# A change to a kernel

A Trainium2 kernel in raw Bass. Each change is traced through the code before it is run; then its result is given, and at the end why.

## The inputs

From the reference program:

~~~python
kernel_name = 'mk_dlrm_tower_d1_rec_r8_1f33e9'
~~~

The reference program's inputs, by name, type and shape:

~~~text
dense_ctx: float32 [512, 16]
ids: int32 [512, 32]
tbl_0: float32 [1250, 16]
tbl_1: float32 [1250, 16]
tbl_2: float32 [1250, 16]
tbl_3: float32 [125000, 16]
tbl_4: float32 [1000, 16]
tbl_5: float32 [125000, 16]
tbl_6: float32 [1000, 16]
tbl_7: float32 [1000, 16]
tbl_8: float32 [1250, 16]
tbl_9: float32 [1000, 16]
tbl_10: float32 [1000, 16]
tbl_11: float32 [125000, 16]
tbl_12: float32 [12500, 16]
tbl_13: float32 [125000, 16]
tbl_14: float32 [1000, 16]
tbl_15: float32 [1000, 16]
tbl_16: float32 [12500, 16]
tbl_17: float32 [1250, 16]
tbl_18: float32 [1250, 16]
tbl_19: float32 [1250, 16]
tbl_20: float32 [1000, 16]
tbl_21: float32 [12500, 16]
tbl_22: float32 [12500, 16]
tbl_23: float32 [1250, 16]
tbl_24: float32 [125000, 16]
tbl_25: float32 [12500, 16]
tbl_26: float32 [125000, 16]
tbl_27: float32 [1250, 16]
tbl_28: float32 [1250, 16]
tbl_29: float32 [12500, 16]
tbl_30: float32 [1250, 16]
tbl_31: float32 [1250, 16]
W_top1: float32 [208, 512]
b_top1: float32 [512]
W_top2: float32 [512, 256]
b_top2: float32 [256]
W_top3: float32 [256, 1]
L0_rec_W0: float32 [32, 32, 64]
L0_rec_W1: float32 [32, 64, 64]
L0_rec_W2: float32 [32, 64, 64]
~~~

## The kernel

This version passes the check below. Parts that the changes do not touch are left out, as marked.

~~~python
from contextlib import ExitStack
import concourse.bass as bass
from concourse import mybir
F32 = mybir.dt.float32
I32 = mybir.dt.int32
ALU = mybir.AluOpType
ACT = mybir.ActivationFunctionType
AX_X = mybir.AxisListType.X
P = 128
BATCH, FIELDS, DIM, HID = 512, 32, 16, 64
CHUNK = 32
N = CHUNK * DIM
PAIR = 2 * N
PAIRS = BATCH // (2 * CHUNK)
STREAMS = 2
MREP = 4
HROWS = P // MREP
TILES = FIELDS // MREP
HHALF = HID // HROWS
L0TILES = FIELDS // 2 // MREP
# ... lines 21 to 28 stand in the diff
HALVES = [b for b, block in enumerate(BLOCKS) if block[2] == N]
def stream(b):
    return BLOCKS[b][0] % STREAMS
def by_field(b):
    return int(BLOCKS[b][0] >= NARROW_PAIRS)
def scratch_copies(b):
    return 1 if b in DIRECT or by_field(b) else 2
def blocks_before(b):
    return [a for a in range(b) if BLOCKS[a][0] == BLOCKS[b][0] - STREAMS]
def turn(b):
    return sum(1 for a in range(b) if stream(a) == stream(b))
BEGUN = [(0, 0), (1, 0), (0, 1), (2, 0), (0, 2), (1, 1), (0, 3), (1, 2), (2, 1), (2, 2), (1, 3), (0, 4), (0, 5),
# ... lines 41 to 46 stand in the diff
HALF = [(2, 0), (1, 2), (2, 2), (1, 3), (2, 4), (1, 7), (2, 7)]
POOL_TILES = {(1, 0): 0, (2, 0): 0, (1, 1): 1, (2, 1): 0, (1, 2): 0, (2, 2): 0, (1, 3): 0, (2, 3): 3, (1, 4): 1,
    (1, 5): 5, (2, 4): 3, (2, 5): 4, (1, 6): 4, (1, 7): 3, (2, 6): 4, (2, 7): 5, (1, 8): 6, (1, 9): 4, (2, 8): 3,
    (2, 9): 6}
FIRST_GATHERS = 21
# ... lines 52 to 66 left out
VTILES = 9
WARMING = 0
PRING = 4
FRING = 3
RRING = 3
GRING = 4
IN_FLIGHT = 3
# ... lines 74 to 80 stand in the diff
DIRECT_FACTORS = [(OWN, 0), (1, 2), (3, ACROSS)]
def fields_order(b):
    return range(TILES) if not POOL_TILES[(1, b)] else [0, 1, 6, 2, 3, 7, 4, 5]
def first_factor(step):
    held = {0: lambda b: len(DIRECT_FACTORS) if b in DIRECT else HHALF if b in BURST else 1}
    return sum(held.get(layer, lambda b: HHALF)(b) for layer, b in BEGUN[:BEGUN.index(step)])
def apart(step):
    return step[0] == 0 and step[1] in BURST and first_factor(step) % FRING == FRING - 1
def vector_units(step):
    layer, b = step
    if layer == 0:
# ... lines 92 to 103 left out
def pool_units(step):
    layer, b = step
# ... lines 106 to 122 left out
def vector_program():
    program = []
    for step in BEGUN:
        mine = [(step, u) for u in range(len(vector_units(step)))]
        if step in INSIDE:
# ... lines 128 to 133 left out
def tensor_program():
    program = []
    for step in BEGUN:
        mine = [(step, who, u) for who, u in tensor_units(step)]
        if step in INSIDE:
            at = program.index((BEGUN[BEGUN.index(step) - 1], "v", INSIDE[step]))
            program[at:at] = mine
        else:
            program += mine
    for step, g in FACTORS:
        if (step in SPREAD or step in HALF or burst(step)) and g == 1:
            continue
        if step in SPREAD or step in HALF or spread_from_gathered(step) or burst(step):
            turns = range(L0TILES) if burst(step) else [L0TILES - 1]
            for t in turns:
                after = turn_after(step, t) if burst(step) else spread_after(step, g)
                made = VECTOR[after - 1]
                at = program.index((made[0], "v", made[1])) + 1 if after else 0
                while program[at][1] in ("spread", "wave", "turn"):
                    at += 1
# ... lines 154 to 159 stand in the diff
    return program
VECTOR = vector_program()
def vectors_to(step):
    return max(i for i, (of, _) in enumerate(VECTOR) if of == step) + 1
def source(step):
# ... lines 165 to 169 left out
def factor_entries(step, u):
    g, t, _ = vector_units(step)[u]
    if burst(step):
        return [(step, 0), (step, 1)]
    if spread_from_gathered(step):
# ... lines 175 to 187 stand in the diff
    return max(spread_free(step), VECTOR.index((step, 0)) - TURN_LEAD + t * TURN_STEP)
def spread_after(step, g):
    if spread_from_gathered(step):
        return max(factor_free((step, g)), max(0, VECTOR.index((step, 0)) - 2))
    if step in HALF:
        return max(factor_free((step, 0)), min(vectors_to(source(step)) + 1, VECTOR.index((step, 0))))
    return max(spread_free(step), min(vectors_to(source(step)) + 1, VECTOR.index((step, 0))))
TENSOR = tensor_program()
ORDER = sorted(BEGUN, key=lambda step: max(i for i, (of, who, u) in enumerate(TENSOR) if of == step and who != "join"))
POOLS = [(step, u) for step in BEGUN for u in range(len(pool_units(step)))]
POOLS_USED = [(step, u) for step, who, u in TENSOR if who == "p"]
assert VECTOR == [(step, u) for step, who, u in TENSOR if who == "v"]
assert sorted(POOLS) == sorted(POOLS_USED)
def pools_to(step):
    return max([i + 1 for i, (of, _) in enumerate(POOLS) if of == step], default=0)
def pools_used_to(step):
    return max([i + 1 for i, (of, _) in enumerate(POOLS_USED) if of == step], default=0)
# ... lines 205 to 208 left out
def places():
    at, out = 0, []
    for step, u in VECTOR:
# ... lines 212 to 214 left out
        over = [j for j, (first, tiles, _) in enumerate(out) if first < at + nt and at < first + tiles]
# ... lines 216 to 219 left out
PLANE = [entry for entry in POOLS if entry[0][0]]
PRODUCT_USED = [POOLS_USED.index(entry) + 1 for entry in PLANE]
COLUMNS = [0]
for _step, _u in VECTOR:
    COLUMNS.append(COLUMNS[-1] + vector_units(_step)[_u][2] * BLOCKS[_step[1]][2])
def sum_places():
    places, due = {}, list(ORDER)
    for i in range(len(VECTOR)):
        while due and vectors_to(due[0]) <= i + 1 and COLUMNS[i + 1] - COLUMNS[vectors_to(due[0])] >= 6 * PAIR:
# ... lines 229 to 234 stand in the diff
    for step in BEGUN:
        if step in PAIRED:
            due.append((COLUMNS[vectors_to(step)] + RELU_LAG, "fold", step, 0))
        due.append((COLUMNS[vectors_to(step)] + (JOIN_LAG if step in PAIRED else 0) + RELU_LAG, "relu", step, 0))
        for g in range(HHALF if step[0] else 0 if burst(step) else 1):
            free = COLUMNS[factor_free((step, g))]
            if spread_from_gathered(step):
                due.append((COLUMNS[spread_after(step, 0)], "own", step, 0))
            elif step in SPREAD:
                if step in COPIED and g == 1:
                    due.append((COLUMNS[spread_after(step, g)] + SPREAD_LAG, "copy", step, g))
            elif step[0]:
                if step not in HALF or g == 1:
                    due.append((max(free, COLUMNS[vectors_to(source(step))] + RELAY_LAG), "put", step, g))
            else:
                first = COLUMNS[VECTOR.index((step, 0))]
                due.append((max(free, first - OWN_LEAD), "put", step, g))
    relus = [item for item in due if item[1] in ("fold", "relu")]
    puts, late = sorted((item for item in due if item not in relus), key=lambda item: FACTORS.index(item[2:])), 0
# ... lines 254 to 260 stand in the diff
assert [step for what, step, g in SCALAR if what == "relu"] == ORDER
assert [step for what, step, g in SCALAR if what == "copy"] == COPIED
def cin_dlrm(nc, table, ids, first_row, unit, pairs, turned, across, w0a, w0b, w0c, w1, w2, wt1, bt1, wt2,
             bt2, wt3, wt1_dense, dense, out):
    with ExitStack() as ctx:
        def sb(name, shape, dt=F32):
            return ctx.enter_context(nc.sbuf_tensor(name, shape, dt))
        def ps(name, shape):
            return ctx.enter_context(nc.psum_tensor(name, shape, F32))
        def sem(name):
            return ctx.enter_context(nc.semaphore(name))
        fields_dram = [nc.dram_tensor(f"fields{b}", (2 * FIELDS, block[2]), F32).ap()
                       for b, block in enumerate(BLOCKS)]
        ids_sb = sb("ids_sb", [P, PAIRS * GATHERS], I32)
        first_sb = sb("first_sb", [P, 2], I32)
        index = sb("index", [P, PAIRS * GATHERS], I32)
        gathered = sb("gathered", [P, GRING, GATHERS, DIM])
        own = [sb(f"own{s}", [P, PAIR]) for s in range(STREAMS)]
        rotated = sb("rotated", [P, L0TILES, PAIR])
        opposite = [sb(f"opposite{s}", [P, PAIR // QUART]) for s in range(STREAMS)]
        fields = [sb(f"fields_sb{s}", [P, TILES, PAIR]) for s in range(STREAMS)]
        hidden = [sb(f"hidden{s}", [P, HHALF, PAIR]) for s in range(STREAMS)]
        relu_out = [sb(f"relu_out{n}", [P, N]) for n in range(RRING)]
        vz = sb("vz", [P, VTILES, PAIR])
        pz = sb("pz", [P, PRING, PAIR])
        oz = sb("oz", [P, PAIR // QUART])
        unit_sb = sb("unit_sb", [P, P])
        pairs_sb = sb("pairs_sb", [P, HID])
        folds = sb("folds", [P, N])
        turned_sb = sb("turned_sb", [P, L0TILES, P])
        across_sb = sb("across_sb", [P, P])
        w0c_sb = sb("w0c_sb", [P, 2, QUART, HID])
        w_sb = [sb("w0_sb", [P, L0TILES, HID]),
                sb("w1_sb", [P, HHALF * TILES, HID]), sb("w2_sb", [P, HHALF * TILES, HID])]
        feats = [sb(f"feats{layer}", [P, PAIRS, CHUNK]) for layer in range(3)]
        wt1_sb = sb("wt1_sb", [P, F_TOP1])[:, :]
# ... lines 297 to 304 stand in the diff
        w0a_sb = vz[:, 0, 0:L0TILES * HID]
# ... lines 306 to 312 stand in the diff
        ids_in = sem("ids_in")
        index_ready = sem("index_ready")
        rows_in = [sem(f"rows_in{b}") for b in range(len(BLOCKS))]
        scratch_in = [[sem(f"scratch_in{b}_{c}") for c in range(scratch_copies(b))] for b in range(len(BLOCKS))]
        own_in = [sem(f"own_in{s}") for s in range(STREAMS)]
        rotated_in = [sem(f"rotated_in{t}") for t in range(L0TILES)]
        opposite_in = [sem(f"opposite_in{s}") for s in range(STREAMS)]
        fields_in = [[sem(f"fields_in{s}_{t}") for t in range(TILES)] for s in range(STREAMS)]
        w0_in, w0_ready, w1_in, w2_in = sem("w0_in"), sem("w0_ready"), sem("w1_in"), sem("w2_in")
        unit_in = sem("unit_in")
        wave_done, own_copied = sem("wave_done"), sem("own_copied")
        top_in, stack01_in = sem("top_in"), sem("stack01_in")
        factor_put, factor_spread, hidden_copied = sem("factor_put"), sem("factor_spread"), sem("hidden_copied")
        vz_ready, vz_used = sem("vz_ready"), sem("vz_used")
        pz_ready, pz_used = sem("pz_ready"), sem("pz_used")
        folded, joined = sem("folded"), sem("joined")
        relu_done, sums_done = sem("relu_done"), sem("sums_done")
        relayed = {(step, g): sem(f"relayed{step[0]}_{step[1]}_{g}") for step in BEGUN
                   if step[0] and step not in SPREAD for g in range(HHALF) if g or step not in HALF}
# ... lines 332 to 337 stand in the diff
            return factor[FACTORS.index((step, g)) % FRING][:, :, 0:half]
        def acc_of(step, ab):
            return acc[ab * HID:(ab + 1) * HID, ORDER.index(step) % 2, 0:BLOCKS[step[1]][2] // 2]
        def relu_of(step):
            return relu_out[ORDER.index(step) % RRING][:, 0:BLOCKS[step[1]][2] // 2]
# ... lines 343 to 345 left out
        def slot_of(step, held):
            g = next(e for e, of in enumerate(DIRECT_FACTORS) if held in of)
            half = BLOCKS[step[1]][2] // 2
            at = DIRECT_FACTORS[g].index(held) * half
            return factor[FACTORS.index((step, g)) % FRING][:, :, at:at + half]
        def burst_banks(step):
            a, b = (FACTORS.index((step, g)) % FRING for g in range(2))
            return factors[:, 2 * a:2 * a + 4, :] if b == a + 1 else factors[:, :, :]
        def burst_bank(step, q):
            return factors[:, 2 * sorted(FACTORS.index((step, g)) % FRING for g in range(2))[q // 2] + q % 2, :]
        def quarter_rows(b):
            pair, _, _, first, rows = BLOCKS[b]
            return gathered[:, pair % GRING, first:first + rows, :].rearrange("p b d -> p (b d)")
# ... lines 359 to 365 left out
            return b not in DIRECT and b - 1 not in DIRECT and BLOCKS[b - 1][0] == BLOCKS[b][0]
        def relayed_halves(step):
            return [1] if step in HALF else range(HHALF)
        def pools_read(step):
# ... lines 370 to 380 stand in the diff
            sp.dma_start(ids_sb[:, :], ids).then_inc(ids_in, 16)
            sp.dma_start(first_sb[:, :], first_row).then_inc(ids_in, 16)
            sp.dma_start(unit_sb[:, :], unit).then_inc(unit_in, 16)
            sp.dma_start(turned_sb[:, :, :], turned).then_inc(unit_in, 16)
# ... lines 385 to 391 left out
            sp.dma_start(wt3_sb[:, :], wt3).then_inc(top_in, 16)
            sp.dma_start(bt1_sb[:, :], bt1).then_inc(top_in, 16)
            sp.dma_start(bt2_sb[:, :], bt2).then_inc(top_in, 16)
            def scratch(b):
                pair, _, _, first, rows = BLOCKS[b]
                sp.wait_ge(rows_in[b], 16 * rows)
# ... lines 398 to 409 left out
            def layer0_operands(b):
# ... lines 411 to 413 left out
                for a in blocks_before(b):
                    sp.wait_ge(vz_ready, vectors_to((0, a)))
# ... lines 416 to 433 left out
                if b - 1 not in DIRECT + BURST:
                    sp.wait_ge(vz_ready, vectors_to((0, b - 1)))
# ... lines 436 to 443 left out
            def field_tiles(b):
                _, col, cols, _, _ = BLOCKS[b]
                span, s = fields_dram[b], stream(b)
                for a in blocks_before(b):
                    sp.wait_ge(vz_ready, vectors_to((2, a)))
# ... lines 449 to 453 left out
                for k, t in enumerate(order):
                    each = bass.AP(span.tensor, span.offset + MREP * t * cols,
                                   [[0, HROWS], [cols, MREP], [1, cols]])
                    if b in HALVES and stream(b - 1) == s:
                        sp.wait_ge(fields_in[s][t], landed(b - 1))
                    if k >= flying:
                        sp.wait_ge(fields_in[s][order[k - flying]], landed(b))
                    sp.dma_start(fields[s][:, t, col:col + cols], each).then_inc(fields_in[s][t], 16)
            def top_weights():
# ... lines 463 to 491 stand in the diff
                pair, j = divmod(i, GATHERS)
                b, first = next((b, first) for b, (of, _, _, first, rows) in enumerate(BLOCKS)
                                if of == pair and first <= j < first + rows)
                pool.wait_ge(rows_in[b], 16 * (j - first + 1))
            def gather(i):
                pair, j = divmod(i, GATHERS)
                b = next(b for b, (of, _, _, first, rows) in enumerate(BLOCKS)
                         if of == pair and first <= j < first + rows)
                if j == 0 and pair >= GRING:
                    before = max(a for a in range(len(BLOCKS)) if BLOCKS[a][0] == pair - GRING)
                    for a in range(before):
                        if BLOCKS[a][0] == pair - GRING:
                            pool.wait_ge(vz_ready, vectors_to((0, a)))
# ... lines 505 to 509 left out
                    if before in DIRECT + BURST:
                        pool.wait_ge(vz_ready, vectors_to((0, before)))
# ... lines 512 to 522 left out
                nc.gpsimd.indirect_dma_start(
                    gathered[:, pair % GRING, j, :], None, table,
                    bass.IndirectOffsetOnAxis(ap=index[:, i:i + 1], axis=0)).then_inc(rows_in[b], 16)
# ... lines 526 to 571 left out
        def _(dve):
# ... lines 573 to 575 left out
            def product(i):
                step, u = VECTOR[i]
                layer, b = step
# ... lines 579 to 603 left out
                nc.vector.tensor_tensor(vz[:, at:at + nt, 0:cols].rearrange("p t (a n) -> p t a n", n=half),
                                        src[:, t:t + nt, col:col + cols].rearrange("p t (a n) -> p t a n", n=half),
                                        factor_of(step, g)[:, None, :, :].broadcast_to([P, nt, 2, half]),
                                        ALU.mult).then_inc(vz_ready, 1)
            def direct_product(step, t, nt, at):
# ... lines 609 to 611 left out
                if t == ACROSS:
                    nc.vector.tensor_tensor(vz[:, at, 0:quarter], quarter_rows(step[1]),
                                            slot_of(step, t)[:, 0, 0:quarter], ALU.mult).then_inc(vz_ready, 1)
# ... lines 615 to 617 left out
                if nt == 1:
                    nc.vector.tensor_tensor(vz[:, at, 0:cols].rearrange("p (a n) -> p a n", n=half), whole,
                                            slot_of(step, t), ALU.mult).then_inc(vz_ready, 1)
                    return
                both = factor[FACTORS.index((step, 1)) % FRING][:, :, :].rearrange("p a (t n) -> p t a n", t=2)
                nc.vector.tensor_tensor(vz[:, at:at + nt, 0:cols].rearrange("p t (a n) -> p t a n", n=half),
                                        whole[:, None, :, :].broadcast_to([P, nt, 2, half]), both,
                                        ALU.mult).then_inc(vz_ready, 1)
            def burst_product(step, t, nt, at):
# ... lines 627 to 631 left out
                made = vz[:, at:at + nt, 0:cols]
                if apart(step):
                    by = burst_banks(step).rearrange("p (a q) x -> p a q x", q=2)[:, ::2, :, t * quarter:(t + 1) * quarter]
                    nc.vector.tensor_tensor(made.rearrange("p t (a q x) -> p (t a) q x", a=2, q=2),
                                            whole.rearrange("p (a q x) -> p a q x", a=2, q=2), by,
                                            ALU.mult).then_inc(vz_ready, 1)
                    return
                by = burst_banks(step)[:, :, t * quarter:(t + nt) * quarter].rearrange("p q (t x) -> p t q x", t=nt)
                nc.vector.tensor_tensor(made.rearrange("p t (q x) -> p t q x", q=QUART),
                                        whole.rearrange("p (q x) -> p q x", q=QUART)[:, None, :, :]
                                        .broadcast_to([P, nt, QUART, quarter]), by,
                                        ALU.mult).then_inc(vz_ready, 1)
            def dim_sums(step):
                layer, b = step
                pair, col, cols, _, _ = BLOCKS[b]
                first, count = col // DIM // 2, cols // DIM // 2
                dve.wait_ge(relu_done, ORDER.index(step) + 1)
                nc.vector.tensor_reduce(feats[layer][:, pair, first:first + count],
                                        relu_of(step).rearrange("p (b d) -> p b d", d=DIM),
                                        op=ALU.add, axis=AX_X).then_inc(sums_done, 1)
            for i in range(len(VECTOR)):
                product(i)
                for done in SUMS_AFTER.get(i, []):
                    dim_sums(done)
            for done in SUMS_LAST:
                dim_sums(done)
# ... lines 658 to 670 stand in the diff
                _, col, cols, _, _ = BLOCKS[step[1]]
# ... lines 672 to 677 stand in the diff
                else:
                    act.wait_ge(relayed[step, g], 32)
                    src = hidden_of(step, g)
                nc.scalar.activation(factor_of(step, g), src.rearrange("p (a n) -> p a n", a=2),
                                     ACT.Copy).then_inc(factor_put, 1)
            def copy_own(step):
                _, col, cols, _, _ = BLOCKS[step[1]]
                act.wait_ge(factor_spread, SPREADS.index((step, 0)) + 1)
                nc.scalar.activation(own[stream(step[1])][:, col:col + cols].rearrange("p (a n) -> p a n", a=2),
                                     slot_of(step, OWN), ACT.Copy).then_inc(own_copied, 1)
            def copy_hidden(step, g):
# ... lines 689 to 691 left out
                nc.scalar.activation(hidden_of(step, g).rearrange("p (a n) -> p a n", a=2), factor_of(step, g),
                                     ACT.Copy).then_inc(hidden_copied, 1)
# ... lines 694 to 697 left out
            def fold(step):
# ... lines 699 to 702 left out
                nc.scalar.activation(folds[:, :], acc[:, ORDER.index(step) % 2, :], ACT.Copy).then_inc(folded, 1)
            def relu(step):
# ... lines 705 to 709 left out
                if n >= RRING:
                    layer, b = before = ORDER[n - RRING]
                    act.wait_ge(sums_done, n - RRING + 1)
                    if (layer + 1, b) in SPREAD or (layer + 1, b) in HALF:
                        act.wait_ge(factor_spread, SPREADS.index(((layer + 1, b), 0)) + 1)
                    if layer < 2 and (layer + 1, b) not in SPREAD:
                        for g in relayed_halves((layer + 1, b)):
                            act.wait_ge(relayed[(layer + 1, b), g], 32)
                half = BLOCKS[step[1]][2] // 2
                nc.scalar.activation(relu_of(step), acc[:, n % 2, 0:half], ACT.Relu).then_inc(relu_done, 1)
            def relay(step):
                _, col, cols, _, _ = BLOCKS[step[1]]
                s = stream(step[1])
                act.wait_ge(relu_done, ORDER.index(step) + 1)
                if pools_read((step[0] + 1, step[1])):
                    act.wait_ge(pz_ready, pools_read((step[0] + 1, step[1])))
                for g in relayed_halves((step[0] + 1, step[1])):
                    for ab in range(2):
                        row, at = ab * HID + g * HROWS, col + ab * cols // 2
# ... lines 729 to 736 stand in the diff
                elif what == "copy":
                    copy_hidden(step, g)
                elif what == "fold":
                    fold(step)
                else:
                    relu(step)
                    if step[0] < 2 and (step[0] + 1, step[1]) not in SPREAD:
                        relay(step)
# ... lines 745 to 751 stand in the diff
                nc.scalar.activation(top2[:, m, half_batch(h)], top2_bank(m, h),
                                     ACT.Relu, bias=bt2_sb[:, m:m + 1]).then_inc(top2_done[m][h], 1)
        @block.tensor
        def _(pe):
# ... lines 756 to 761 stand in the diff
                for g in range(1 if step in HALF else HHALF):
                    for ab in range(2):
                        row = ab * HID + g * HROWS
                        last = nc.tensor.matmul(factor_of(step, g)[:, ab, :], unit_sb[row:row + HROWS, :],
                                                relu_of(before)[row:row + HROWS, :], start=True, stop=True)
                last.then_inc(factor_spread, 1)
            def turn_rows(step, t):
                b = step[1]
                rows, quarter = quarter_rows(b), BLOCKS[b][2] // QUART
                if t == 0:
                    pe.wait_ge(rows_in[b], 16 * BLOCKS[b][4])
                    if spread_free(step):
                        pe.wait_ge(vz_ready, spread_free(step))
                for q in range(QUART):
                    row = slice(q * FIELDS, (q + 1) * FIELDS)
                    last = nc.tensor.matmul(burst_bank(step, q)[:, t * quarter:(t + 1) * quarter],
                                            turned_sb[row, t, :], rows[row, :], start=True, stop=True)
                if t == L0TILES - 1:
                    last.then_inc(factor_spread, 1)
            def spread_gathered(step, g, wave):
                b = step[1]
                rows, quarter = quarter_rows(b), BLOCKS[b][2] // QUART
                if wave:
                    pe.wait_ge(wave_done, WAVES.index((step, g)) + 1)
                else:
                    pe.wait_ge(rows_in[b], 16 * BLOCKS[b][4])
                    if factor_free((step, g)):
                        pe.wait_ge(vz_ready, factor_free((step, g)))
                for held in DIRECT_FACTORS[g]:
                    if held == ACROSS:
                        continue
                    for ab in range(2):
                        q = 2 * ab + wave
                        row = slice(q * FIELDS, (q + 1) * FIELDS)
                        by = unit_sb[row, :] if held == OWN else turned_sb[row, held, :]
                        last = nc.tensor.matmul(slot_of(step, held)[:, ab, wave * quarter:(wave + 1) * quarter],
                                                by, rows[row, :], start=True, stop=True)
                if wave and ACROSS in DIRECT_FACTORS[g]:
                    last = nc.tensor.matmul(slot_of(step, ACROSS)[:, 0, 0:quarter], across_sb[:, :], rows,
                                            start=True, stop=True)
                last.then_inc(factor_spread if wave else wave_done, 1)
            def contract(step, who, u, start, stop):
                layer, b = step
                cols = BLOCKS[b][2]
                half, quarter = cols // 2, cols // QUART
                if start and ORDER.index(step) >= 2:
                    pe.wait_ge(relu_done, ORDER.index(step) - 1)
                if who == "v":
                    g, t, nt = vector_units(step)[u]
                    i = VECTOR.index((step, u))
                    pe.wait_ge(vz_ready, i + 1)
# ... lines 813 to 820 left out
                if layer == 0 and t == L0TILES:
                    pieces = []
                    for q in (0, 2, 1, 3):
                        part = slice(q % 2 * quarter, (q % 2 + 1) * quarter)
                        last = nc.tensor.matmul(acc_of(step, q // 2)[:, part], w0c_sb[:, by_field(b), q, :], quarters,
                                                start=False, stop=q % 2 == 1)
                for j, (kt, z) in enumerate(pieces):
                    if step in PAIRED:
                        side = tiles_of(step).index(kt)
                        last = nc.tensor.matmul(acc[side % 2 * HID:(side % 2 + 1) * HID, ORDER.index(step) % 2, 0:cols],
# ... lines 831 to 833 left out
                    for ab in range(2):
                        last = nc.tensor.matmul(acc_of(step, ab), w_sb[layer][:, kt, :],
                                                z[:, ab * half:(ab + 1) * half],
                                                start=start and j == 0, stop=stop and j == len(pieces) - 1)
                last.then_inc(vz_used if who == "v" else pz_used, 1)
            def tiles_of(step):
                out = []
                for of, who, u in TENSOR:
                    if of == step and who == "v":
                        g, t, nt = vector_units(step)[u]
                        out += [g * TILES + t + j for j in range(nt)]
                    elif of == step and who == "p":
                        g, t = pool_units(step)[u]
                        out.append(g * TILES + t)
                return out
            def join(step):
                half = BLOCKS[step[1]][2] // 2
                pe.wait_ge(folded, JOINED.index(step) + 1)
                for ab in range(2):
# ... lines 853 to 867 stand in the diff
            for _ in range(WARMING):
                nc.tensor.matmul(acc[:, 1, 0:P], unit_sb[:, :], unit_sb[:, :], start=True, stop=True)
            pe.wait_ge(w0_ready, 1)
            pe.wait_ge(w1_in, 16)
            pe.wait_ge(w2_in, 16)
            for at, (step, who, u) in enumerate(TENSOR):
                if who == "wave" or who == "spread" and spread_from_gathered(step):
                    spread_gathered(step, u, 0 if who == "wave" else 1)
                elif who == "turn":
                    turn_rows(step, u)
                elif who == "spread" and burst(step):
                    turn_rows(step, L0TILES - 1)
                elif who == "spread":
# ... lines 881 to 886 stand in the diff
            pe.wait_ge(top_in, TOP_LOADS)
            pe.wait_ge(stack01_in, 64)
            pe.wait_ge(vz_ready, len(VECTOR))
            for m in range(F_TOP1 // P):
                row = slice(m * HROWS, (m + 1) * HROWS)
                nc.tensor.matmul(top1_bank(m), wt1_dense_sb[row, :], dense_sb[row, :], start=True, stop=False)
            top1_first(0)
            top1_first(1)
            pe.wait_ge(sums_done, len(ORDER))
            for ab in range(2):
                top1_half(ab, ab).then_inc(top1_wave, 1)
            top1_first(2)
            pe.wait_ge(top1_wave, 2)
            for ab in range(2):
                top1_half(1 - ab, ab).then_inc(top1_ps, 1)
            top1_first(3)
            for ab in range(2):
                top1_half(2 + ab, ab).then_inc(top1_wave, 1)
# ... lines 905 to 907 left out
            for ab in range(2):
                top1_half(3 - ab, ab).then_inc(top1_ps, 1)
# ... lines 910 to 915 left out
            top2_part(0, 0, 2)
            pe.wait_ge(top1_done[3], 1)
            top2_part(0, 0, 3).then_inc(top2_ps, 1)
            for h in range(2):
# ... lines 920 to 930 stand in the diff
    import numpy as np
    import concourse.bacc as bacc
    from concourse.bass_utils import run_bass_kernel_spmd
    tables = [inputs[f"tbl_{f}"] for f in range(FIELDS)]
    first = np.cumsum([0] + [t.shape[0] for t in tables[:-1]])
    table = np.concatenate([np.asarray(t) for t in tables], axis=0)
    ids = np.array(inputs["ids"]).reshape(PAIRS, QUART, GATHERS, FIELDS)
    for pair in {BLOCKS[b][0] for b in HALVES}:
        ids[pair] = (ids[pair].reshape(2, 2, 2, GATHERS // 2, FIELDS).transpose(0, 2, 1, 3, 4)
                     .reshape(ids[pair].shape))
    ids = np.concatenate([ids[:NARROW_PAIRS].transpose(1, 3, 0, 2).reshape(P, NARROW_PAIRS * GATHERS),
                          ids[NARROW_PAIRS:].transpose(3, 1, 0, 2).reshape(P, (PAIRS - NARROW_PAIRS) * GATHERS)],
                         axis=1)
    first_row = np.stack([np.tile(first.astype(np.int32), QUART), np.repeat(first.astype(np.int32), QUART)], axis=1)
    w0 = np.asarray(inputs["L0_rec_W0"])
    w0a = np.zeros((FIELDS, MREP, L0TILES, HID), w0.dtype)
# ... lines 947 to 952 left out
    w0c = np.zeros((QUART, FIELDS, 2, QUART, HID), w0.dtype)
    for i in range(QUART):
        w0c[i, :, 0, i] = w0[h, (h + FIELDS // 2) % FIELDS]
        w0c.reshape(FIELDS, QUART, 2, QUART, HID)[:, i, 1, i] = w0[h, (h + FIELDS // 2) % FIELDS]
    unit = np.zeros((HHALF * 2, HROWS, HROWS, MREP), np.float32)
    unit[:, np.arange(HROWS), np.arange(HROWS)] = 1
    turned = np.zeros((QUART, FIELDS, L0TILES, FIELDS, MREP), np.float32)
    across = np.zeros((QUART, FIELDS, QUART, FIELDS), np.float32)
# ... lines 961 to 963 left out
        across[i, (h + FIELDS // 2) % FIELDS, i, h] = 1
    def upper(w):
        w = np.asarray(w).reshape(TILES, MREP, HHALF, HROWS, HID).transpose(3, 1, 2, 0, 4)
        return np.ascontiguousarray(w.reshape(P, HHALF * TILES, HID))
# ... lines 968 to 975 stand in the diff
        "table": table, "ids": ids, "first_row": first_row, "unit": unit.reshape(P, P),
        "pairs": np.tile(np.eye(HID, dtype=np.float32), (2, 1)),
        "turned": turned.reshape(P, L0TILES, P), "across": across.reshape(P, P),
        "w0a": w0a.reshape(P, -1), "w0b": w0b.reshape(P, -1),
        "w0c": w0c.reshape(P, 2, QUART, HID),
        "w1": upper(inputs["L0_rec_W1"]), "w2": upper(inputs["L0_rec_W2"]),
        "wt1": np.asarray(inputs["W_top1"]), "bt1": columns(inputs["b_top1"], F_TOP1 // P),
        "wt2": np.asarray(inputs["W_top2"]), "bt2": columns(inputs["b_top2"], F_TOP2 // P),
        "wt3": columns(inputs["W_top3"], F_TOP2 // P),
        "wt1_dense": wt1_dense.reshape(P, P), "dense": dense.reshape(P, BATCH),
    }
    nc = bacc.Bacc("TRN2", target_bir_lowering=False, num_devices=1)
    arrays = {f"in_{k}": np.ascontiguousarray(v) for k, v in arrays.items()}
    args = [nc.dram_tensor(k, v.shape, mybir.dt.from_np(v.dtype), kind="ExternalInput").ap()
            for k, v in arrays.items()]
    out = nc.dram_tensor("out_y", (BATCH, 1), F32, kind="ExternalOutput").ap()
# ... lines 992 to 994 left out
~~~

## The check

Each version is built for the chip and then run in the instruction-level simulator with its race detector on. The run must end, and the outputs must be finite and agree with the reference within bounds. A version can fail by a data race, a semaphore race, a deadlock, NaN or inf, wrong values, a read of memory that it has not written, or a refusal by the build. The simulator fills memory that was never written with NaN and refuses most reads of bytes that still belong to an earlier tile.

## Change 1, to the kernel above

~~~diff
--- before.py
+++ after.py
@@ -21,8 +21,12 @@
 QUART = 4
 GATHERS = 2 * CHUNK // QUART
 F_TOP1, F_TOP2 = 512, 256
-TOP_LOADS = 9 * 16
+TOP_LOADS = 11 * 16
 NARROW_PAIRS = 2
+EARLY_PAIRS = 2
+EARLY = 2 * EARLY_PAIRS * CHUNK
+LATE_HALF = (PAIRS - EARLY_PAIRS) * CHUNK
+LATE = 2 * LATE_HALF
 BLOCKS = [(pair, half * N, N, half * GATHERS // 2, GATHERS // 2) for pair in range(NARROW_PAIRS) for half in range(2)]
 BLOCKS += [(pair, 0, PAIR, 0, GATHERS) for pair in range(NARROW_PAIRS, PAIRS)]
 LAST = len(BLOCKS) - 1
@@ -41,6 +45,10 @@
     (2, 3), (1, 4), (1, 5), (2, 4), (0, 6), (2, 5), (0, 7), (1, 6), (1, 7), (0, 8), (2, 6), (2, 7), (0, 9), (1,
     8), (1, 9), (2, 8), (2, 9)]
 INSIDE = {}
+TOP_STEP = (2, 4)
+TOP_AT = (-4, -4, -3, -3, -1, 0, 2)
+TOP_ITEMS = [("top1", m) for m in range(F_TOP1 // P)] + [("top2", m) for m in range(F_TOP2 // P)] + [("y", 0)]
+TOP_FACTOR = (("top", 0), 0)
 DIRECT = (0,)
 BURST = (1, 2, 3)
 SPREAD = [(1, 0), (2, 3), (1, 4), (1, 5), (1, 9)]
@@ -74,7 +82,7 @@
 IN_FLIGHT_DIRECT = 3
 LOADS = [('scratch', 0), ('fields', 0), ('scratch', 1), ('operands', 1), ('fields', 1), ('scratch', 2),
     ('operands', 2), ('scratch', 3), ('operands', 3), ('fields', 2), ('scratch', 4), ('operands', 4), ('fields',
-    3), ('scratch', 5), ('operands', 5), ('fields', 4), ('fields', 5), ('weights', 0), ('scratch', 6), ('operands', 6),
+    3), ('scratch', 5), ('operands', 5), ('fields', 4), ('fields', 5), ('weights', 0), ('early', 0), ('scratch', 6), ('operands', 6),
     ('scratch', 7), ('operands', 7), ('fields', 6), ('fields', 7), ('scratch', 8), ('operands', 8), ('scratch',
     9), ('operands', 9), ('fields', 8), ('fields', 9)]
 OWN, ACROSS = -1, L0TILES
@@ -154,6 +162,12 @@
                 program.insert(at, (step, "turn", t) if t < L0TILES - 1 else (step, "spread", g))
             if spread_from_gathered(step):
                 program.insert(at - 1 if step == BEGUN[0] and g == 1 else at, (step, "wave", g))
+    for n, (what, m) in enumerate(TOP_ITEMS):
+        made = VECTOR[top_after(n) - 1]
+        at = program.index((made[0], "v", made[1])) + 1
+        while program[at][1] in ("spread", "top1", "top2"):
+            at += 1
+        program.insert(at, (TOP_FACTOR[0], what, m))
     for step in PAIRED:
         at = max(i for i, item in enumerate(program) if item[0] == step and item[1] in ("v", "p")) + 2
         program.insert(at, (step, "join", 0))
@@ -175,13 +189,18 @@
         g = next(e for e, held in enumerate(DIRECT_FACTORS) if t in held)
     return [(step, g)]
 FACTORS = list(dict.fromkeys(entry for step, u in VECTOR for entry in factor_entries(step, u)))
-FACTOR_USED = [max(i for i, (step, u) in enumerate(VECTOR)
+FACTORS.insert(FACTORS.index((TOP_STEP, 0)), TOP_FACTOR)
+def top_after(n):
+    return VECTOR.index((TOP_STEP, 0)) + TOP_AT[n]
+FACTOR_USED = [top_after(len(TOP_ITEMS) - 1) + 1 if entry == TOP_FACTOR else max(i for i, (step, u) in enumerate(VECTOR)
                    if entry in factor_entries(step, u)) + 1
                for entry in FACTORS]
 def factor_free(entry):
     e = FACTORS.index(entry)
     wide = [FACTOR_USED[f] for f in range(e) if FACTORS[f][0] != entry[0] and apart(FACTORS[f][0])]
     return max(wide + [FACTOR_USED[e - FRING] if e >= FRING else 0])
+def behind_top(entry):
+    return FACTORS.index(entry) - FRING == FACTORS.index(TOP_FACTOR)
 def spread_free(step):
     return max(factor_free((step, g)) for g in range(HHALF))
 def turn_after(step, t):
@@ -229,6 +248,7 @@
             places.setdefault(i, []).append(due.pop(0))
     return places, due
 SUMS_AFTER, SUMS_LAST = sum_places()
+TOP_LAG = PAIR
 RELU_LAG, JOIN_LAG, SPREAD_LAG, RELAY_LAG, OWN_LEAD = PAIR, PAIR, PAIR, 9 * PAIR, 2 * PAIR
 def scalar_program():
     due = []
@@ -254,7 +274,8 @@
     for k, (at, *work) in enumerate(puts):
         late = max(late, at)
         puts[k] = (late, *work)
-    due = relus + puts
+    tops = [(COLUMNS[top_after(n)] + TOP_LAG, what, TOP_FACTOR[0], m) for n, (what, m) in enumerate(TOP_ITEMS)]
+    due = tops + relus + puts
     return [work for _, *work in sorted(due, key=lambda item: item[0])]
 SCALAR = scalar_program()
 PUT = [(step, g) for what, step, g in SCALAR if what == "put"]
@@ -297,8 +318,14 @@
         wt1c_sb = sb("wt1c_sb", [P, F_TOP1])[:, :]
         wt1_dense_sb = sb("wt1_dense_sb", [P, P])[:, :]
         wt2_sb = sb("wt2_sb", [P, F_TOP1 // P, F_TOP2])[:, :, :]
-        stack01 = sb("stack01", [P, BATCH])[:, :]
-        dense_sb = sb("dense_sb", [P, BATCH])[:, :]
+        stack01 = sb("stack01", [P, LATE])[:, :]
+        dense_sb = sb("dense_sb", [P, LATE])[:, :]
+        wt1e_sb = sb("wt1e_sb", [HID + DIM, F_TOP1])
+        early01 = sb("early01", [P, EARLY])
+        early2 = sb("early2", [HID + DIM, EARLY])
+        early_top1 = sb("early_top1", [P, F_TOP1 // P, EARLY])
+        early_top2 = sb("early_top2", [P, F_TOP2 // P, EARLY])
+        early_y = sb("early_y", [1, EARLY])
         wt3_sb = sb("wt3_sb", [P, F_TOP2 // P])
         bt1_sb = sb("bt1_sb", [P, F_TOP1 // P])
         bt2_sb = sb("bt2_sb", [P, F_TOP2 // P])
@@ -306,7 +333,7 @@
         w0b_sb = vz[:, 1, 0:L0TILES * HID]
         top1 = vz[:, 0:2, :].rearrange("p a (m n) -> p (a m) n", n=BATCH)
         top2 = vz[:, 2, :].rearrange("p (m n) -> p m n", n=BATCH)
-        y_sb = vz[:, 3, 0:P]
+        y_sb = vz[:, 3, 0:LATE_HALF // 2]
         factors = ps("factor", [P, 2 * FRING, N])
         factor = [factors[:, 2 * n:2 * n + 2, :] for n in range(FRING)]
         acc = ps("acc", [P, 2, N])
@@ -332,6 +359,7 @@
         top1_wave, top1_ps = sem("top1_wave"), sem("top1_ps")
         top1_done = [sem(f"top1_done{m}") for m in range(F_TOP1 // P)]
         top2_ps, top2_done = sem("top2_ps"), [[sem(f"top2_done{m}_{h}") for h in range(2)] for m in range(2)]
+        early_in, early_ps, early_done = sem("early_in"), sem("early_ps"), sem("early_done")
         y_ps, y_done, out_done = sem("y_ps"), sem("y_done"), sem("out_done")
         def factor_of(step, g):
             half = BLOCKS[step[1]][2] // 2
@@ -370,11 +398,13 @@
             return max([pools_to(of) for of in BEGUN[:BEGUN.index(step)]
                         if of[0] and pool_units(of) and stream(of[1]) == stream(step[1])], default=0)
         def half_batch(h):
-            return slice(h * (BATCH // 2), (h + 1) * (BATCH // 2))
+            return slice(h * LATE_HALF, (h + 1) * LATE_HALF)
         def top1_bank(m):
-            return factor[m // 2][:, m % 2, :]
+            return factor[m // 2][:, m % 2, 0:LATE]
         def top2_bank(m, h):
             return acc[:, 1, half_batch(0)] if (m, h) == (1, 1) else factor[2][:, m, half_batch(h)]
+        def early_bank(n):
+            return factor[FACTORS.index(TOP_FACTOR) % FRING][:, n, :]
         block = ctx.enter_context(nc.Block())
         @block.sync
         def _(sp):
@@ -463,29 +493,44 @@
                 sp.dma_start(wt1_sb, wt1[0:2 * HID, :]).then_inc(top_in, 16)
                 for ab in range(2):
                     sp.dma_start(wt1c_sb[ab * HID:(ab + 1) * HID, :], wt1[2 * HID:3 * HID, :]).then_inc(top_in, 16)
-                sp.dma_start(dense_sb, dense).then_inc(top_in, 16)
+                sp.dma_start(dense_sb, dense[:, EARLY:]).then_inc(top_in, 16)
+                sp.dma_start(wt1e_sb[:, :], wt1[2 * HID:, :]).then_inc(top_in, 16)
+                sp.dma_start(early2[HID:HID + DIM, :], dense[0:DIM, 0:EARLY]).then_inc(top_in, 16)
                 sp.dma_start(wt1_dense_sb, wt1_dense).then_inc(top_in, 16)
                 sp.dma_start(wt2_sb, wt2.rearrange("(m p) n -> p m n", p=P)).then_inc(top_in, 16)
+            def early_sums():
+                last = max(b for b, block in enumerate(BLOCKS) if block[0] < EARLY_PAIRS)
+                for layer in range(3):
+                    sp.wait_ge(sums_done, max(ORDER.index((layer, b)) for b in range(last + 1)) + 1)
+                    to, first = (early2, 0) if layer == 2 else (early01, layer * HID)
+                    for ab in range(2):
+                        sp.dma_start(to[first:first + HID, ab * (EARLY // 2):(ab + 1) * (EARLY // 2)],
+                                     feats[layer][ab * HID:(ab + 1) * HID, 0:EARLY_PAIRS, :]
+                                     .rearrange("p c j -> p (c j)")).then_inc(early_in, 16)
             for what, b in LOADS:
                 if what == "weights":
                     top_weights()
+                elif what == "early":
+                    early_sums()
                 elif what == "scratch":
                     scratch(b)
                 elif what == "operands":
                     layer0_operands(b)
                 else:
                     field_tiles(b)
-            half_cols = BATCH // 2
+            sp.wait_ge(early_done, len(TOP_ITEMS))
+            sp.dma_start(out[0:EARLY, :].rearrange("(c a j) o -> o a c j", a=2, j=CHUNK),
+                         early_y[:, :].rearrange("o (a c j) -> o a c j", a=2, j=CHUNK)).then_inc(out_done, 16)
             for layer in range(2):
                 sp.wait_ge(sums_done, ORDER.index((layer, LAST)) + 1)
                 for ab in range(2):
-                    sp.dma_start(stack01[layer * HID:(layer + 1) * HID, ab * half_cols:(ab + 1) * half_cols],
-                                 feats[layer][ab * HID:(ab + 1) * HID, :, :].rearrange("p c j -> p (c j)")) \
+                    sp.dma_start(stack01[layer * HID:(layer + 1) * HID, half_batch(ab)],
+                                 feats[layer][ab * HID:(ab + 1) * HID, EARLY_PAIRS:, :].rearrange("p c j -> p (c j)")) \
                       .then_inc(stack01_in, 16)
             sp.wait_ge(y_done, 1)
-            sp.dma_start(out.rearrange("(h c a j) o -> a h (o c) j", h=2, a=2, j=CHUNK), y_sb[0::HROWS, :]) \
+            sp.dma_start(out[EARLY:, :].rearrange("(h c a j) o -> a h (o c) j", h=2, a=2, j=CHUNK), y_sb[0::HROWS, :]) \
               .then_inc(out_done, 16)
-            sp.wait_ge(out_done, 16)
+            sp.wait_ge(out_done, 32)
         @block.gpsimd
         def _(pool):
             def rows_landed(i):
@@ -658,13 +703,13 @@
             dve.wait_ge(top_in, TOP_LOADS)
             for m in range(1, F_TOP1 // P, 2):
                 dve.wait_ge(top1_ps, m + 1)
-                nc.vector.tensor_scalar(top1[:, m, :], top1_bank(m), bt1_sb[:, m:m + 1], 0.0,
+                nc.vector.tensor_scalar(top1[:, m, 0:LATE], top1_bank(m), bt1_sb[:, m:m + 1], 0.0,
                                         op0=ALU.add, op1=ALU.max).then_inc(top1_done[m], 1)
             dve.wait_ge(top2_ps, 3)
             nc.vector.tensor_scalar(top2[:, 1, half_batch(1)], top2_bank(1, 1), bt2_sb[:, 1:2], 0.0,
                                     op0=ALU.add, op1=ALU.max).then_inc(top2_done[1][1], 1)
             dve.wait_ge(y_ps, 1)
-            nc.vector.tensor_copy(y_sb, acc[:, 0, 0:P]).then_inc(y_done, 1)
+            nc.vector.tensor_copy(y_sb, acc[:, 0, 0:LATE_HALF // 2]).then_inc(y_done, 1)
         @block.scalar
         def _(act):
             def put_factor(step, g):
@@ -672,6 +717,8 @@
                 s = stream(step[1])
                 if factor_free((step, g)):
                     act.wait_ge(vz_ready, factor_free((step, g)))
+                if behind_top((step, g)):
+                    act.wait_ge(early_done, len(TOP_ITEMS))
                 if step[0] == 0:
                     act.wait_ge(own_in[s], operands_in(step[1]))
                     src = own[s][:, col:col + cols]
@@ -729,8 +776,21 @@
                         act.dma_start(hidden[s][:, g, at:at + cols // 2],
                                       relu_of(step)[row:row + HROWS, None, :]
                                       .broadcast_to([HROWS, MREP, cols // 2])).then_inc(relayed[(step[0] + 1, step[1]), g], 16)
+            def early_top(what, m):
+                act.wait_ge(early_ps, max(n for n, item in enumerate(TOP_ITEMS) if item[0] == what) + 1)
+                if what == "top1":
+                    nc.scalar.activation(early_top1[:, m, :], early_bank(0)[:, m * EARLY:(m + 1) * EARLY],
+                                         ACT.Relu, bias=bt1_sb[:, m:m + 1]).then_inc(early_done, 1)
+                elif what == "top2":
+                    nc.scalar.activation(early_top2[:, m, :], early_bank(1)[:, m * EARLY:(m + 1) * EARLY],
+                                         ACT.Relu, bias=bt2_sb[:, m:m + 1]).then_inc(early_done, 1)
+                else:
+                    nc.scalar.activation(early_y[:, :], early_bank(1)[0:1, 2 * EARLY:3 * EARLY],
+                                         ACT.Copy).then_inc(early_done, 1)
             for what, step, g in SCALAR:
-                if what == "put":
+                if what in ("top1", "top2", "y"):
+                    early_top(what, g)
+                elif what == "put":
                     put_factor(step, g)
                 elif what == "own":
                     copy_own(step)
@@ -745,7 +805,7 @@
             act.wait_ge(top_in, TOP_LOADS)
             for m in range(0, F_TOP1 // P, 2):
                 act.wait_ge(top1_ps, m + 2)
-                nc.scalar.activation(top1[:, m, :], top1_bank(m),
+                nc.scalar.activation(top1[:, m, 0:LATE], top1_bank(m),
                                      ACT.Relu, bias=bt1_sb[:, m:m + 1]).then_inc(top1_done[m], 1)
             for m, h in ((0, 0), (0, 1), (1, 0)):
                 act.wait_ge(top2_ps, m + 1)
@@ -756,6 +816,8 @@
             def spread(step):
                 before = source(step)
                 pe.wait_ge(relu_done, ORDER.index(before) + 1)
+                if any(behind_top((step, g)) for g in range(1 if step in HALF else HHALF)):
+                    pe.wait_ge(early_done, len(TOP_ITEMS))
                 free = factor_free((step, 0)) if step in HALF else spread_free(step)
                 if free:
                     pe.wait_ge(vz_ready, free)
@@ -853,15 +915,38 @@
                     last = nc.tensor.matmul(acc_of(step, ab), pairs_sb[:, :], folds[:, ab * half:(ab + 1) * half],
                                             start=True, stop=True)
                 last.then_inc(joined, 1)
+            def early_top(what, m):
+                if what == "top1":
+                    if m == 0:
+                        pe.wait_ge(top_in, TOP_LOADS)
+                        pe.wait_ge(early_in, 96)
+                        pe.wait_ge(vz_ready, factor_free(TOP_FACTOR))
+                    to = early_bank(0)[:, m * EARLY:(m + 1) * EARLY]
+                    nc.tensor.matmul(to, wt1_sb[:, m * P:(m + 1) * P], early01[:, :], start=True, stop=False)
+                    last = nc.tensor.matmul(to, wt1e_sb[:, m * P:(m + 1) * P], early2[:, :], start=False, stop=True)
+                elif what == "top2":
+                    to = early_bank(1)[:, m * EARLY:(m + 1) * EARLY]
+                    for k in range(F_TOP1 // P):
+                        if m == 0:
+                            pe.wait_ge(early_done, k + 1)
+                        last = nc.tensor.matmul(to, wt2_sb[:, k, m * P:(m + 1) * P], early_top1[:, k, :],
+                                                start=k == 0, stop=k == F_TOP1 // P - 1)
+                else:
+                    for k in range(F_TOP2 // P):
+                        if k == 0:
+                            pe.wait_ge(early_done, len(TOP_ITEMS) - 1)
+                        last = nc.tensor.matmul(early_bank(1)[0:1, 2 * EARLY:3 * EARLY], wt3_sb[:, k:k + 1],
+                                                early_top2[:, k, :], start=k == 0, stop=k == F_TOP2 // P - 1)
+                last.then_inc(early_ps, 1)
             def top1_first(m):
                 nc.tensor.matmul(top1_bank(m), wt1_sb[:, m * P:(m + 1) * P], stack01, start=False, stop=False)
             def top2_part(m, h, k):
-                to, rows = (factor[2][:, 0, :], top1[:, k, :]) if m == 0 else (top2_bank(1, h), top1[:, k, half_batch(h)])
+                to, rows = (factor[2][:, 0, 0:LATE], top1[:, k, 0:LATE]) if m == 0 else (top2_bank(1, h), top1[:, k, half_batch(h)])
                 return nc.tensor.matmul(to, wt2_sb[:, k, m * P:(m + 1) * P], rows,
                                         start=k == 0, stop=k == F_TOP1 // P - 1)
             def top1_half(m, ab):
                 row = slice(ab * HID, (ab + 1) * HID)
-                sums = feats[2][row, :, :].rearrange("p c j -> p (c j)")
+                sums = feats[2][row, EARLY_PAIRS:, :].rearrange("p c j -> p (c j)")
                 return nc.tensor.matmul(top1_bank(m)[:, half_batch(ab)], wt1c_sb[row, m * P:(m + 1) * P], sums,
                                         start=False, stop=(m + ab) % 2 == 1)
             pe.wait_ge(unit_in, 64)
@@ -881,6 +966,8 @@
                     spread(step)
                 elif who == "join":
                     join(step)
+                elif who in ("top1", "top2", "y"):
+                    early_top(who, u)
                 else:
                     mine = [k for k, item in enumerate(TENSOR) if item[0] == step and item[1] in ("v", "p")]
                     contract(step, who, u, at == mine[0], at == mine[-1])
@@ -920,11 +1007,12 @@
                 top2_part(1, h, 2)
                 top2_part(1, h, 3).then_inc(top2_ps, 1)
             for m in range(F_TOP2 // P):
-                for n in range(BATCH // P):
+                for n in range(4):
                     if n % 2 == 0:
                         pe.wait_ge(top2_done[m][n // 2], 1)
-                    last = nc.tensor.matmul(acc[n * HROWS:n * HROWS + 1, 0, 0:P], wt3_sb[:, m:m + 1],
-                                            top2[:, m, n * P:(n + 1) * P],
+                    part = slice(n * (LATE_HALF // 2), (n + 1) * (LATE_HALF // 2))
+                    last = nc.tensor.matmul(acc[n * HROWS:n * HROWS + 1, 0, 0:LATE_HALF // 2], wt3_sb[:, m:m + 1],
+                                            top2[:, m, part],
                                             start=m == 0, stop=m == F_TOP2 // P - 1)
             last.then_inc(y_ps, 1)
 def kernel(**inputs):
@@ -968,8 +1056,9 @@
     def columns(v, tiles):
         return np.ascontiguousarray(np.asarray(v).reshape(tiles, P).T)
     dense = np.zeros((P // HROWS, HROWS, BATCH), np.float32)
-    dense[:, :DIM] = (np.asarray(inputs["dense_ctx"]).reshape(PAIRS, 2, CHUNK, DIM).transpose(3, 1, 0, 2)
-                      .reshape(DIM, BATCH))
+    ctx = np.asarray(inputs["dense_ctx"]).reshape(PAIRS, 2, CHUNK, DIM).transpose(3, 1, 0, 2)
+    dense[:, :DIM] = np.concatenate([ctx[:, :, :EARLY_PAIRS].reshape(DIM, EARLY), ctx[:, :, EARLY_PAIRS:].reshape(DIM, LATE)],
+                                    axis=1)
     wt1_dense = np.zeros((P // HROWS, HROWS, P), np.float32)
     wt1_dense[:, :DIM] = np.asarray(inputs["W_top1"])[3 * HID:].reshape(DIM, F_TOP1 // P, P).transpose(1, 0, 2)
     arrays = {
~~~

### Trace

1. Hunks in order.
 - Constants: TOP_LOADS 11*16; EARLY=128, LATE_HALF=192, LATE=384.
 - TOP_STEP, TOP_AT, seven TOP_ITEMS, and a pseudo-factor TOP_FACTOR.
 - LOADS gains ('early', 0) after weights.
 - tensor_program inserts seven PE items.
 - FACTORS gains TOP_FACTOR before ((2,4),0); FACTOR_USED, behind_top.
 - SCALAR gains seven ACT items.
 - SBUF: stack01 and dense_sb shrink; wt1e_sb, early01, early2, early_top1, early_top2, early_y are added.
 - Semaphores early_in, early_ps, early_done.
 - Banks top1_bank, top2_bank, early_bank.
 - SP: loads, early_sums, two output DMAs.
 - DVE and ACT tail widths; early waits in put_factor and spread.
 - PE early_top and tail; host dense order.

2. Space. Bytes per partition:
 - ids, first_row and index 1032, gathered 4096, own 8192, rotated 16384, opposite 2048: 31752.
 - fields 65536, hidden 16384, relu_out 6144, vz 36864, pz 16384, oz 1024: 174088.
 - unit 512, pairs 256, folds 2048, turned 2048, across 512, w0c 2048, w_sb 9216, feats 3072: 193800.
 - wt1 2048, wt1c 2048, wt1_dense 512, wt2 4096: 202504.
 - stack01 and dense 3072, wt1e 2048, early01 512, early2 512, early_top1 2048, early_top2 1024, early_y 512, small ones 32: 212264.

 The Trainium skill's SBUF page gives about 208 KiB usable after the descriptor scratch, about 212,800. The margin is about 550 bytes, and rounding the four small tensors up to 32 bytes costs under 100. It fits narrowly.

3. Load counts. The old nine top_in loads are wt1, two wt1c, dense, wt1_dense, wt2, wt3, bt1, bt2. Adding wt1e and the dense rows of early2 gives 11, so 176 matches. `pe.wait_ge(early_in, 96)` is 3 layers times 2 halves times 16, every increment needed. out_done is waited only at 32, both DMAs. ACT reads bt1 behind early_ps, and PE waited on top_in before that, so the bias is loaded.

4. Shapes and rows. wt1[128:] has 208-128=80 rows, equal to HID+DIM. early2 rows 0:64 hold layer 2 and 64:80 dense, the order of wt1 rows 128:192 and 192:208. early01 holds layers 0 and 1 against wt1_sb rows 0:128. All 80 rows of early2 are written before `pe.wait_ge(early_in, 96)` and the top_in wait pass.

5. Column order. early01 column is a*64+c*32+j with c in 0..1. The host takes ctx[:, :, :2] as (a,c,j). Output rows `(c a j) o -> o a c j` match. Late: half_batch(a) is 192 wide, six pairs. Part n covers columns 96n, so n = 2a+h with three pairs each; `(h c a j)` over 384 rows gives c=3, and y_sb[0::32] has 4 rows of 96. The orders agree.

6. Can SP hang at early_sums? It waits for sums up to (2,3). Loads ahead are fields 4 and 5 and weights; top_weights starts directly with DMAs. fields 5 shows a wait on vectors_to((2,3)); lines 449 to 453 are left out. The sum of (2,3) falls six PAIR columns later, inside (1,4), whose products need only fields 4, already issued. Step (0,6), which needs the later loads, follows (2,4) in BEGUN. SP gets past.

7. Which slot does TOP take? With two entries per layer 1 step, FACTORS runs (1,4)0, (1,4)1, (1,5)0, (1,5)1, TOP, (2,4)0, (2,4)1, (0,6)0. TOP reuses the slot of (1,4)1, and `pe.wait_ge(vz_ready, factor_free(TOP_FACTOR))` waits for its last DVE product. But (1,4) is in SPREAD and copy_hidden may read that slot on ACT. Does anything order that read before PE's write? The copy serves the pool tile of (1,4); PE contracts (1,4)'s "p" item among that step's items, before those of (1,5). Pool's wait on hidden_copied is in left-out lines. There is a second check: (2,4) is HALF, and its spread waits relu_done for (1,4), but that comes after top1, so it does not help here. The pz chain is what orders it.

8. The neighbours after the shift. (2,4)0 now overwrites (1,5)0, read by DVE; spread waits vz_ready for factor_free((2,4),0). (2,4)1 is put by ACT over (1,5)1; ACT's own copy of (1,5)1 comes earlier in puts, sorted by FACTORS index, and the put waits vz_ready for factor_free((2,4),1), the last DVE product of (1,5)1, which in left-out lines waits for that copy. (0,6)0 overwrites TOP; behind_top is true, and put_factor waits `early_done` 7.

9. Does that ACT wait on itself for ever? y is due at COLUMNS[i+2]+PAIR, i being the first product of (2,4). The put of (0,6) is due no earlier than factor_free, COLUMNS[i+3], which is at least COLUMNS[i+2]+PAIR for full-width products. A tie keeps tops first, since `due = tops + relus + puts` is sorted stably. So y is issued before that put.

10. PE against ACT.
 - PE: top1 items after VECTOR[i-5], [i-5], [i-4], [i-4]; top2 after [i-2] and [i-1]; y after [i+1].
 - ACT top1 waits early_ps 4, due COLUMNS[i-4]+PAIR and later. relu of (1,4) is due at COLUMNS[i-4]+PAIR too, and PE issues all four top1 items before the (2,4) spread, so a (2,4) spread standing before top2 is met.
 - PE top2 needs early_done 1..4; ACT issues those before the put of (2,4)1, whose free point is COLUMNS[i].
 - ACT top2 waits early_ps 6, and PE needs nothing later from ACT to reach it. PE y needs early_done 6.
 - PAIRED joins write acc[..., 0:cols], so cols at most 512; (1,5) has 1024 and no join stands there.

 No cycle appears.

11. Banks within early_top. Each top1 group in early_bank(0) finishes its two matmuls before the next start=True, so clearing bits harms no open group. ACT reads only after all four. Top2 writes bank 1 while ACT may read bank 0. ACT reads of bank 1 start at early_ps 6, and y's matmul into that bank waits early_done 6, after those reads. y's M=1 output at partition 0 is 128 columns, inside the bank.

12. TOP's step is ("top", 0). apart tests step[0]==0, false. Definitions of burst and spread_from_gathered are left out; a layer test rejects the string. Item filters use "v", "p" and "join", so the VECTOR and POOLS assertions are untouched.

13. Tail. top1_bank(m) is 384 wide, stack01 and dense_sb 384, sums feats[2][row, 2:] 192. top2_bank(1,1) is acc bank 1, 192 wide; outputs stay under 512 fp32. feats reads for early use pairs 0 and 1, while DVE later writes pairs 2 and up, disjoint bytes.

14. Weighing. No fault was found. The riskiest new access is PE's top1 write over the (1,4)1 factor slot, closed by `pe.wait_ge(vz_ready, factor_free(TOP_FACTOR))` for DVE, and by the preceding "p" contraction for ACT's copy. The remaining doubt is the narrow space margin and the left-out helpers. The forecast is a pass.

Verdict before the run: it passes the check (chance of passing: 83 in 100).

### Result

The version passed the check.

## Why change 1 passed

A near version failed with a data race:

~~~text
PsumBankConflict: PSUM bank conflict (core 0): Activation READ(factor) and the earlier PE WRITE(factor) both use PSUM bank 2, partitions 0-31, and nothing orders them: the earlier instruction is PE instruction #399 and engine Activation is only synchronized with PE instructions through #397.
Prior Instruction I-2569 :  PE Matmult out=[dt.float32@factor_set+1152:[[3072, 128], [1, 128]]] in=[dt.float32@early2_set:[[128, 80], [1, 128]], dt.float32@wt1e_sb_set+128:[[512, 80], [1, 128]]] start_tensor_calc=False stop_tensor_calc=True tile_size=(128, 128) tile_position=(0, 0)  update:S[early_ps]++1
[cut]
~~~

From that version to this one:

~~~diff
--- before.py
+++ after.py
@@ -47,5 +47,5 @@
 INSIDE = {}
 TOP_STEP = (2, 4)
-TOP_AT = (1, 1, 2, 2, 4, 5, 7)
+TOP_AT = (-4, -4, -3, -3, -1, 0, 2)
 TOP_ITEMS = [("top1", m) for m in range(F_TOP1 // P)] + [("top2", m) for m in range(F_TOP2 // P)] + [("y", 0)]
 TOP_FACTOR = (("top", 0), 0)
@@ -778,5 +778,5 @@
                                       .broadcast_to([HROWS, MREP, cols // 2])).then_inc(relayed[(step[0] + 1, step[1]), g], 16)
             def early_top(what, m):
-                act.wait_ge(early_ps, TOP_ITEMS.index((what, m)) + 1)
+                act.wait_ge(early_ps, max(n for n, item in enumerate(TOP_ITEMS) if item[0] == what) + 1)
                 if what == "top1":
                     nc.scalar.activation(early_top1[:, m, :], early_bank(0)[:, m * EARLY:(m + 1) * EARLY],
@@ -934,5 +934,6 @@
                 else:
                     for k in range(F_TOP2 // P):
-                        pe.wait_ge(early_done, F_TOP1 // P + k + 1)
+                        if k == 0:
+                            pe.wait_ge(early_done, len(TOP_ITEMS) - 1)
                         last = nc.tensor.matmul(early_bank(1)[0:1, 2 * EARLY:3 * EARLY], wt3_sb[:, k:k + 1],
                                                 early_top2[:, k, :], start=k == 0, stop=k == F_TOP2 // P - 1)
~~~

The tightest place is PSUM bank sharing. Four `top1` outputs of 128 fp32 columns fill the 2 KiB bank `early_bank(0)`. Both `top2` outputs and `y` share `early_bank(1)`. ACT must not read such a bank while PE still writes it.

`act.wait_ge(early_ps, max(n for n, item in enumerate(TOP_ITEMS) if item[0] == what) + 1)` holds every `top1` read until count 4 and every `top2` read until 6. For `y`, `pe.wait_ge(early_done, len(TOP_ITEMS) - 1)` at `k == 0` waits for 6, so both `top2` reads are over.

The near version waited only for the item's own count. Its message places a PE write at `factor_set+1152` = 1024 + 128, in bank 2: the `m=1` output. ACT was synchronized through #397, likely `m=0`'s closing matmul; #399 closes `m=1`. The columns differ, the bank does not.

Its `y` loop waited for only 5 at `k=0`, so PE could write `early_bank(1)` during ACT's read of `top2` `m=1`; that pair is not in the part of the message shown. The new `TOP_AT` moves the work and adds no wait between ACT and PE.

The rule is in the message and in the Trainium skill's PSUM page: two engines may not share bank and quadrant at once, even at disjoint columns.

On a chip. No chip run of this version is shown, and a pass in the simulator leaves that open.

The trace in hindsight. The forecast was right. Step 11 decided it: "ACT reads only after all four" and y's wait for 6 are the lines that separate the versions, though step 14 ranks another access as riskiest.

Step 10 has a false phrase, "PAIRED joins write acc[..., 0:cols]": that write stands in `contract` under `if step in PAIRED`; `join` writes `acc_of(step, ab)`. The conclusion does not depend on it.

The byte total 212264, 176 for the loads, and `early_in` 96 recount correctly. Step 7's pz chain, step 8's copy of (1,5) and step 12's layer tests rested on left-out lines. The pass settles the space margin and, for the simulator, those orderings.

To carry over. When several small matmul outputs are packed into one PSUM bank and quadrant, check that the reader on another engine waits for the last write before it into that bank and quadrant, and that later writes there wait for every earlier read.
